# A change to a kernel

A Trainium2 kernel in raw Bass. Each change is traced through the code before it is run; then its result is given, and at the end why.

## The inputs

From the reference program:

~~~python
kernel_name = 'mk_sandwich_d1_jaxref_r8_631e5f'
~~~

The reference program's inputs, by name, type and shape:

~~~text
L0_attn_x: float32 [4, 512, 256]
L0_attn_Wq1: float32 [256, 128]
L0_attn_Wq2: float32 [128, 512]
L0_attn_Wk1: float32 [256, 128]
L0_attn_Wk2: float32 [128, 512]
L0_attn_Wv: float32 [256, 512]
L0_attn_Wo: float32 [512, 256]
L0_attn_norm_w: float32 [512]
L0_ffn_W1: float32 [6, 1024, 256]
L0_ffn_B1: float32 [6, 1024]
L0_ffn_W2: float32 [6, 256, 1024]
L0_ffn_B2: float32 [6, 256]
L0_ffn_LN_G: float32 [5, 256]
L0_ffn_LN_B: float32 [5, 256]
~~~

## The kernel

This version passes the check below.

~~~python
import numpy as np
import concourse.bass as bass
from concourse import mybir
from contextlib import ExitStack
NT = 4
NB = 6
TOK = 512
TAIL = 2
LAG = 3
RING = 4
EARLY = 2
XR = 4
HR = 4
SR = 2
EPS_LN = 1e-5
EPS_RMS = 1e-6
A_AT = [0.0, 20.4, 55.5, 91.9]
A_LONG = [22.0, 31.5, 43.7, 43.1]
F_AT = 50.01
W_AT = 10.46
F_MIX = 5.97
F_STEP = 2.62
LASTS = {"sync": 0.1, "scalar": 0.55, "vector": 0.6, "gpsimd": 1.2, "tensor": 1.29,
         "_st": 0.34, "_mv": 0.08, "_nm": 0.33, "_rs": 0.96, "_ve": 0.17, "ri": 0.96, "a": 0.34,
         "ms": 0.07, "pev": 0.4, "turn": 0.86, "zk": 0.65, "zq": 0.65, "rms": 0.8, "q": 4.7,
         "mulg": 0.69, "addb": 0.69, "addb2": 0.69, "x1": 0.69, "wp_hi": 0.95, "wp_lo": 1.2, "wv_lo": 2.3,
         "wo_lo": 2.3, "wo_scaled": 1.9, "fin0": 0.34, "fin1": 0.69}
HOP = 0.21
LAND = 2.1
RATE = 3e5
def arrange(queues, ring_free, slot_free, moved):
    todo = {e: sorted(q, key=lambda o: (o[0], o[1])) for e, q in queues.items()}
    order = {e: [] for e in queues}
    clock = {e: 0.0 for e in queues}
    ends, issued = {}, set()
    banks, bank_of, prior = [None] * (RING + EARLY), {}, {}
    shut = set()
    slots, slot_of = [None] * XR, {}
    wire = 0.0
    def lasts(e, done):
        if done is None:
            return LASTS[e] if e != "gpsimd" else 0.69
        return LASTS.get(done[0], LASTS.get(done[0][-3:], LASTS[e]))
    def free(places, freed_by, but=()):
        found = None
        for i, who in enumerate(places):
            if i in but:
                continue
            if who is None:
                at = 0.0
            elif freed_by[who] in ends:
                at = ends[freed_by[who]] + HOP
            else:
                continue
            if found is None or at < found[0]:
                found = (at, i)
        return found
    def start(e, o):
        t = clock[e]
        for w in o[2]:
            if w[0] == "after":
                if w[1] not in issued:
                    return None
            elif w[0] == "ring":
                f = free(banks, ring_free, shut)
                if f is None:
                    return None
                t = max(t, f[0])
                if w[1][0] == "turn" and w[1][1:3] not in slot_of:
                    f = free(slots, slot_free)
                    if f is None:
                        return None
            elif w[0] == "slot":
                if w[1:] not in slot_of:
                    return None
            elif w[0] == "claim":
                f = free(banks[w[1]:w[1] + 1], ring_free)
                if f is None:
                    return None
                t = max(t, f[0])
            elif w in ends:
                t = max(t, ends[w] + HOP)
            else:
                return None
        return t
    while any(todo.values()):
        best = None
        for e, q in todo.items():
            pick = None
            for o in (q[:1] if e == "sync" else q[:160]):
                t = start(e, o)
                if t is None:
                    continue
                rank = (max(t, clock[e] + 0.05), o[0], o[1])
                if pick is None or rank < pick[0]:
                    pick = (rank, t, o)
            if pick and (best is None or pick[1] < best[1]):
                best = (e, *pick[1:])
        assert best, [(e, q[0][0], q[0][4]) for e, q in todo.items() if q]
        e, t, o = best
        done = o[4]
        for w in o[2]:
            if w[0] == "ring":
                i = free(banks, ring_free, shut)[1]
                prior["ring", done] = banks[i] and ring_free[banks[i]]
                banks[i] = done
                bank_of[done] = i
                if done[0] == "turn" and done[1:3] not in slot_of:
                    i = free(slots, slot_free)[1]
                    prior["slot", *done[1:3]] = slots[i] and slot_free[slots[i]]
                    slots[i] = done[1:3]
                    slot_of[done[1:3]] = i
            elif w[0] == "claim":
                prior[w] = banks[w[1]] and ring_free[banks[w[1]]]
                shut.add(w[1])
        clock[e] = t + (0.1 if done in moved else lasts(e, done))
        if done:
            issued.add(done)
            ends[done] = clock[e]
            if done in moved:
                wire = max(wire, clock[e]) + moved[done] / RATE
                ends[done] = wire + LAND
        todo[e].remove(o)
        order[e].append(o)
    return order, bank_of, slot_of, prior
def f_key(g):
    return F_AT + F_MIX * min(g, 16) + F_STEP * max(g - 16, 0)
def sandwich(nc, x, wq1, wk1, wq2, wk2, wv, wo, nw, w1, b1, w2, b2, lng, lnb, ident_in, out):
    f32 = mybir.dt.float32
    f32r = mybir.dt.float32r
    ALU = mybir.AluOpType
    ACT = mybir.ActivationFunctionType
    ctx = ExitStack()
    with ctx:
        def sb(name, shape, dt=f32):
            return ctx.enter_context(nc.sbuf_tensor(name, shape, dt))
        X = sb("X", [128, NT, 4, 256])
        R = sb("R", [128, NT, 4, 256])
        XH = sb("XH", [128, XR, 2, TOK], f32r)
        XL = sb("XL", [128, XR, 2, TOK], f32r)
        WH = sb("WH", [128, 2, 4096], f32r)
        WL = sb("WL", [128, 2, 4096], f32r)
        STG = sb("STG", [128, SR, 1024])
        HF = sb("HF", [128, 3, TOK])
        HH = sb("HH", [128, HR, TOK], f32r)
        HL = sb("HL", [128, HR, TOK], f32r)
        GB = sb("GB", [128, 2, 3, 256])
        B20 = GB[:, 1, 2, :]
        FB = sb("FB", [128, TOK])
        AB = sb("AB", [128, 2, TOK])
        KB = sb("KB", [128, 2, TOK])
        QB = sb("QB", [128, 4, TOK])
        SB = sb("SB", [128, 4, TOK])
        UH = sb("UH", [128, 2, TOK], f32r)
        UL = sb("UL", [128, 2, TOK], f32r)
        OH = sb("OH", [128, 2, TOK], f32r)
        OL = sb("OL", [128, 2, TOK], f32r)
        B1 = sb("B1", [128, NB * 8])
        NW = sb("NW", [128, 4])
        ID = sb("ID", [128, 128])
        ONE = sb("ONE", [128, 1])
        WARM = sb("WARM", [128, 1])
        QU = sb("QU", [128, 1])
        MH = sb("MH", [128, 4])
        ST = sb("ST", [128, NT, 4, 6])
        MV = sb("MV", [128, NT, 4, 2])
        VE = sb("VE", [128, NT, 4])
        RS = sb("RS", [128, NT, 4])
        MS = sb("MS", [128, NT, 4])
        RI = sb("RI", [128, NT, 4])
        BK = [ctx.enter_context(nc.psum_tensor(f"BK{i}", [128, TOK], f32)) for i in range(8)]
        PA = [BK[6], BK[7]]
        ACC = [[BK[4], BK[5]], [BK[6], BK[7]]]
        queues = {e: [] for e in ("sync", "scalar", "vector", "gpsimd", "tensor")}
        sems, place = {}, {}
        ring_free, slot_free = {}, {}
        bank_of, slot_of, moved = {}, {}, {}
        def op(engine, key, waits, emit, done=None, step=1):
            queues[engine].append((key, len(queues[engine]), waits, emit, done, step))
        def product(key, waits, emit, done, freed):
            ring_free[done] = freed
            op("tensor", key, [*waits, ("ring", done)], lambda e: emit(e, bank_of[done]), done)
        def load(key, dst, src, name, waits=(), engine="sync"):
            moved[name] = 4 * int(np.prod(dst.shape))
            op(engine, key, waits, lambda e: e.dma_start(dst, src), name, 16)
        AW = {"q1": 0, "k1": 256, "q2": 512, "k2": 1024, "v": 1536, "o": 2560}
        raw = {"q1": R[:, 3, 0, :], "k1": R[:, 3, 1, :],
               "q2": R[:, 3, 2:4, :].rearrange("p a n -> p (a n)"),
               "k2": R[:, 2, 0:2, :].rearrange("p a n -> p (a n)"),
               "v": R[:, 1, :, :].rearrange("p a n -> p (a n)"),
               "o": STG[:, 0, :]}
        size = {"q1": 256, "k1": 256, "q2": 512, "k2": 512, "v": 1024, "o": 1024}
        srcs = {"q1": wq1, "k1": wk1, "q2": wq2, "k2": wk2, "v": wv, "o": wo}
        for c in range(4):
            load(-100 + c, X[:, 0, c, :], x[0][:, c, :], (f"ldx0{c}",),
                 engine="sync" if c % 2 == 0 else "scalar")
        for w, key in (("q1", -97), ("k1", -96), ("q2", -93), ("k2", -92), ("v", -91)):
            load(key, raw[w], srcs[w], ("ldw_" + w,), engine="scalar" if w in ("q1", "k1") else "sync")
        load(-95, ID[:, :], ident_in, ("ldid",))
        for t in range(1, NT):
            load(-80 + t, X[:, t, :, :], x[t], (f"ldx{t}",))
        load(-85, NW[:, :], nw, ("ldnw",))
        load(-84, raw["o"], srcs["o"], ("ldw_o",))
        load(-70, B1[:, :], b1, ("ldb1",))
        load(-69, B20, b2[0:1, :].to_broadcast([128, 256]), ("ldb2",))
        op("vector", -100, [], lambda e: e.memset(ONE[:, :], 1.0), ("one",))
        op("gpsimd", -100, [], lambda e: e.memset(MH[:, :], -0.5), ("mhalf",))
        op("gpsimd", -99, [], lambda e: e.memset(QU[:, :], 0.25), ("quarter",))
        op("scalar", -98, [("one",)], lambda e: e.activation(WARM[:, :], ONE[:, :], ACT.Silu), ("warm",))
        def split(key, src, hi, lo, name, ready, hi_waits=(), lo_waits=(), lo_engine="gpsimd"):
            op("scalar", key, [*ready, *hi_waits],
               lambda e: e.activation(hi, src, ACT.Copy), (name + "_hi",))
            op(lo_engine, key + 0.5, [(name + "_hi",), *ready, *lo_waits],
               lambda e: e.tensor_tensor(lo, src, hi.bitcast(f32), ALU.subtract), (name + "_lo",))
        for w, key in (("q1", -60), ("k1", -59), ("q2", -12.6), ("k2", -12.4), ("v", -12.2)):
            a = AW[w]
            split(key, raw[w], WH[:, 1, a:a + size[w]], WL[:, 1, a:a + size[w]], "w" + w,
                  [("ldw_" + w,)], lo_engine="vector" if w in ("q1", "k1") else "gpsimd")
        op("gpsimd", -2, [("ldw_o",), ("ldnw",)],
           lambda e: e.tensor_tensor(STG[:, 0, :].rearrange("p (m n) -> p m n", m=4),
                                     STG[:, 0, :].rearrange("p (m n) -> p m n", m=4),
                                     NW[:, :].unsqueeze(2).to_broadcast([128, 4, 256]), ALU.mult),
           ("wo_scaled",))
        split(0.5, raw["o"], WH[:, 1, 2560:3584], WL[:, 1, 2560:3584], "wo", [("wo_scaled",)])
        def piece(p):
            b, i = (p - 1) // 4, (p - 1) % 4
            src = (w1 if i < 2 else w2)[b][:, (i % 2) * 1024:(i % 2) * 1024 + 1024]
            return b, i, src, 1024 * i
        for p in range(1, 1 + 4 * NB):
            b, i, src, a = piece(p)
            if b == 0:
                key = W_AT + 9.0 * i
            else:
                key = f_key(32 * (b - 1)) + 12.0 + 14.0 * i
                if b == 1:
                    key = A_AT[3] + A_LONG[3] + 8.0 + 12.0 * i
            slot = p % SR
            freed = []
            if p >= SR:
                prev = p - SR
                freed = [("wo_lo",)] if prev == 0 else [("wp_lo", prev, 0), ("wp_lo", prev, 1)]
            load(key - 12 if b else -60 + i, STG[:, slot, :], src, (f"ldp{slot}", p), freed)
            if b == 0:
                free = []
            elif b == 1:
                free = [("proj", NT - 1, 3)]
            else:
                free = [("mm2", 4 * (b - 2) + 3, 7)]
            hi, lo = WH[:, b % 2, a:a + 1024], WL[:, b % 2, a:a + 1024]
            op("scalar", key, [(f"ldp{slot}", p), *free],
               lambda e, hi=hi, slot=slot: e.activation(hi, STG[:, slot, :], ACT.Copy), ("wp_hi", p))
            for h in range(2):
                part = slice(512 * h, 512 * h + 512)
                op("gpsimd", key + 1.5 + 2 * h, [("wp_hi", p), (f"ldp{slot}", p), *free],
                   lambda e, hi=hi, lo=lo, slot=slot, part=part: e.tensor_tensor(
                       lo[:, part], STG[:, slot, part], hi[:, part].bitcast(f32), ALU.subtract),
                   ("wp_lo", p, h))
        for b in range(NB - 1):
            key = -10.0 if b == 0 else f_key(24) if b == 1 else f_key(32 * (b - 1)) + 20
            free = [("addb2", 4 * b - 1)] if b else []
            for i, v in enumerate((lng[b:b + 1, :], lnb[b:b + 1, :], b2[b + 1:b + 2, :])):
                load(key + 0.01 * i, GB[:, b % 2, i, :], v.to_broadcast([128, 256]), (f"ldg{b % 2}", b, i), free)
        def stats(key, name, t, src, ready, gap=0.0):
            for c in range(4):
                op("vector", key + gap * c, [w for w in ready(c)],
                   lambda e, c=c: e.bn_stats(ST[:, t, c, :], src[:, c, :]), (name + "_st", t, c))
            for c in range(4):
                op("vector", key + gap * 4 + 0.01 * c, [(name + "_st", t, c)],
                   lambda e, c=c: e.bn_aggr(MV[:, t, c, :], ST[:, t, c, :]), (name + "_mv", t, c))
            op("gpsimd", key + gap * 4 + 0.5, [(name + "_mv", t, 3)],
               lambda e: e.tensor_scalar(VE[:, t, :], MV[:, t, :, 1], EPS_LN, 1.0, ALU.add, ALU.mult),
               (name + "_ve", t))
            op("gpsimd", key + gap * 4 + 0.6, [(name + "_ve", t), ("mhalf",)],
               lambda e: e.tensor_tensor(RS[:, t, :], VE[:, t, :], MH[:, :], ALU.pow),
               (name + "_rs", t))
        def norm(key, name, t, dst, src, gap=0.0, extra=()):
            for c in range(4):
                op("vector", key + gap * c, [(name + "_rs", t), *extra],
                   lambda e, c=c: e.tensor_scalar(dst[:, c, :], src[:, c, :], MV[:, t, c, 0:1],
                                                  RS[:, t, c:c + 1], ALU.subtract, ALU.mult),
                   (name + "_nm", t, c))
        def turn(key, name, t, ready, last_use, gap=1.2):
            slot_free[name, t] = last_use
            for k in range(2):
                def tr(e, bank, k=k):
                    for c in range(4):
                        m = e.transpose(bank[:, c * 128:(c + 1) * 128], R[:, t, c, k * 128:(k + 1) * 128], ID[:, :])
                    return m
                ev = ("turn", name, t, k)
                product(key + gap * k, [*ready, ("ldid",)], tr, ev, ("xlo", name, t, k))
                op("scalar", key + gap * k + 0.8, [ev, ("slot", name, t)],
                   lambda e, k=k, ev=ev: e.activation(XH[:, slot_of[name, t], k, :], bank_of[ev][:, :], ACT.Copy),
                   ("xhi", name, t, k))
                op("vector", key + gap * k + 1.5, [("xhi", name, t, k), ("slot", name, t)],
                   lambda e, k=k, ev=ev: e.tensor_tensor(XL[:, slot_of[name, t], k, :], bank_of[ev][:, :],
                                                         XH[:, slot_of[name, t], k, :].bitcast(f32), ALU.subtract),
                   ("xlo", name, t, k))
        def xt(name, t, k):
            return XH[:, slot_of[name, t], k, :], XL[:, slot_of[name, t], k, :]
        def mm3(e, dst, pairs, first=True, last=True, fresh=None):
            todo = []
            for (sh, sl), (mh, ml) in pairs:
                todo += [(sl, mh), (sh, ml), (sh, mh)]
            for i, (s, m) in enumerate(todo):
                r = e.matmul(dst, s, m, start=first and i == 0, stop=last and i == len(todo) - 1)
            return r
        def w_att(name, a, n):
            a += AW[name]
            return WH[:, 1, a:a + n], WL[:, 1, a:a + n]
        for t in range(NT):
            A, LONG = A_AT[t], A_LONG[t]
            x_in = (lambda c: [(f"ldx0{c}",)]) if t == 0 else (lambda c, t=t: [(f"ldx{t}",)])
            stats(A - 16, "l1", t, X[:, t], x_in, 0.5)
            raw_done = {0: [], 1: [("wv_lo",)], 2: [("wk2_lo",)], 3: [("wq1_lo",), ("wk1_lo",), ("wq2_lo",)]}[t]
            norm(A - 11, "l1", t, R[:, t], X[:, t], 0.5, raw_done)
            turn(A - 7.5, "l1", t, [("l1_nm", t, 3)], ("v", t, 3))
            for q in range(2):
                w = ("q1", "k1")[q]
                ev = ("u", t, q)
                def up(e, bank, w=w, t=t):
                    return mm3(e, bank[:, :], [(w_att(w, 128 * k, 128), xt("l1", t, k)) for k in range(2)])
                product(A - 3 + q, [("xlo", "l1", t, 1), (f"w{w}_lo",)], up, ev, ("ulo", t, q))
                ufree = [] if t < 1 else [("zq" if q == 0 else "zk", t - 1, 3)]
                op("scalar", A - 2 + q, [ev, *ufree],
                   lambda e, q=q, ev=ev: e.activation(UH[:, q, :], bank_of[ev][:, :], ACT.Copy), ("uhi", t, q))
                op("vector", A - 1.4 + q, [("uhi", t, q), *ufree],
                   lambda e, q=q, ev=ev: e.tensor_tensor(UL[:, q, :], bank_of[ev][:, :],
                                                         UH[:, q, :].bitcast(f32), ALU.subtract), ("ulo", t, q))
            for m in range(4):
                ev = ("zq", t, m)
                product(A + 0.8 * m, [("ulo", t, 0), ("wq2_lo",)] + ([("after", ("v", t - 1, 3))] if t else []),
                        lambda e, bank, m=m: mm3(e, bank[:, :], [(w_att("q2", 128 * m, 128), (UH[:, 0, :], UL[:, 0, :]))]),
                        ev, ("zc", t, m))
                used = [(n, t - 1, m) for n in ("osq", "ohi", "olo")] if t else []
                op("vector", A + 0.9 + 0.8 * m, [ev, *used],
                   lambda e, m=m, ev=ev: e.tensor_copy(QB[:, m, :], bank_of[ev][:, :]), ("zc", t, m))
            def silu(e):
                for m in range(4):
                    r = e.activation(QB[:, m, :], QB[:, m, :], ACT.Silu)
                return r
            op("scalar", A + 4.5, [("zc", t, m) for m in range(4)], silu, ("q", t))
            for m in range(4):
                M = A + 2.0 + (LONG - 2) / 4 * m
                i = 4 * t + m
                p = i % 2
                def before(name, d=2, i=i):
                    return [(name, (i - d) // 4, (i - d) % 4)] if i >= d else []
                zk, v = ("zk", t, m), ("v", t, m)
                product(M, [("ulo", t, 1), ("wk2_lo",)],
                        lambda e, bank, m=m: mm3(e, bank[:, :], [(w_att("k2", 128 * m, 128), (UH[:, 1, :], UL[:, 1, :]))]),
                        zk, ("t1", t, m))
                product(M + 1.0, [("xlo", "l1", t, 1), ("wv_lo",), ("after", zk)],
                        lambda e, bank, m=m, t=t: mm3(e, bank[:, :], [(w_att("v", 512 * k + 128 * m, 128), xt("l1", t, k))
                                                                      for k in range(2)]),
                        v, ("kv", t, m))
                ab, kb, qb, hb = AB[:, p, :], KB[:, p, :], QB[:, m, :], SB[:, m, :]
                op("scalar", M + 1.0, [zk, *before("t2", 1)],
                   lambda e, zk=zk: e.activation(FB[:, :], bank_of[zk][:, :], ACT.Tanh, scale=0.5), ("t1", t, m))
                op("scalar", M + 1.7, [("t1", t, m), ("quarter",), *before("scan")],
                   lambda e, kb=kb: e.activation(kb, FB[:, :], ACT.Tanh, scale=0.25, bias=QU[:, :]), ("t2", t, m))
                op("vector", M + 2.4, [("t2", t, m), *before("scan")],
                   lambda e, ab=ab, kb=kb: e.tensor_scalar(ab, kb, 0.5, 0.5, ALU.mult, ALU.add), ("a", t, m))
                op("vector", M + 3.3, [v, ("a", t, m)],
                   lambda e, kb=kb, v=v: e.scalar_tensor_tensor(kb, kb, -1.0, bank_of[v][:, :], ALU.add, ALU.mult),
                   ("kv", t, m))
                op("vector", M + 4.8, [("kv", t, m), ("a", t, m)] + ([("rms", t - 1)] if t else []),
                   lambda e, ab=ab, kb=kb, hb=hb: e.tensor_tensor_scan(hb, ab, kb, 0.0, ALU.mult, ALU.add),
                   ("scan", t, m))
                op("gpsimd", M + 6.0, [("scan", t, m), ("q", t)],
                   lambda e, qb=qb, hb=hb: e.tensor_tensor(qb, qb, hb, ALU.mult), ("o", t, m))
                op("scalar", M + 7.4, [("o", t, m), *before("proj")],
                   lambda e, qb=qb, p=p: e.activation(OH[:, p, :], qb, ACT.Copy), ("ohi", t, m))
                op("scalar", M + 8.0, [("o", t, m)],
                   lambda e, qb=qb, hb=hb: e.activation(hb, qb, ACT.Square), ("osq", t, m))
                op("vector", M + 8.1, [("o", t, m), ("ohi", t, m), *before("proj")],
                   lambda e, qb=qb, p=p: e.tensor_tensor(OL[:, p, :], qb, OH[:, p, :].bitcast(f32), ALU.subtract),
                   ("olo", t, m))
                def proj(e, p=p, m=m):
                    wh, wl = w_att("o", 256 * m, 256)
                    for c in range(4):
                        oh, ol = (h[:, p, c * 128:(c + 1) * 128] for h in (OH, OL))
                        dst = PA[c // 2][:, (c % 2) * 256:(c % 2) * 256 + 256]
                        for i, (s, w) in enumerate(((ol, wh), (oh, wl), (oh, wh))):
                            r = e.matmul(dst, s, w, start=(m == 0 and c % 2 == 0 and i == 0),
                                         stop=(m == 3 and i == 2), skip_group_check=True)
                    return r
                op("tensor", M + 8.8, [("olo", t, m), ("ohi", t, m), ("wo_lo",)]
                   + ([("after", ("proj", t, m - 1))] if m else [("pev", t - 1, 3)] if t else []), proj, ("proj", t, m))
            for m in range(1, 4):
                op("gpsimd", A + 2.0 + (LONG - 2) / 4 * m + 8.6,
                   [("osq", t, m), ("osq", t, 0) if m == 1 else ("ssum", t, m - 1)],
                   lambda e, m=m: e.tensor_tensor(SB[:, 0, :], SB[:, 0, :], SB[:, m, :], ALU.add), ("ssum", t, m))
            def rms(e, bank):
                for c in range(4):
                    r = e.matmul(bank[:, c:c + 1], SB[:, 0, c * 128:(c + 1) * 128], ONE[:, :],
                                 start=(c == 0), stop=True, skip_group_check=True)
                return r
            Z = M + 9.5
            product(Z, [("ssum", t, 3), ("one",)], rms, ("rms", t), ("ms", t))
            op("vector", Z + 0.3, [("rms", t)],
               lambda e, t=t: e.tensor_scalar(MS[:, t, :], bank_of["rms", t][:, 0:4], 0.25 / 512, EPS_RMS,
                                              ALU.mult, ALU.add), ("ms", t))
            op("gpsimd", Z + 0.5, [("ms", t), ("mhalf",)],
               lambda e, t=t: e.tensor_tensor(RI[:, t, :], MS[:, t, :], MH[:, :], ALU.pow), ("ri", t))
            for c in range(4):
                op("vector", Z + 1.6 + 0.3 * c, [("ri", t), *(("proj", t, m) for m in range(4)), ("turn", "l1", t, 1)],
                   lambda e, t=t, c=c: e.tensor_scalar(R[:, t, c, :], PA[c // 2][:, (c % 2) * 256:(c % 2) * 256 + 256],
                                                       RI[:, t, c:c + 1], -0.5, ALU.mult, ALU.mult), ("pev", t, c))
            stats(Z + 3, "l2", t, R[:, t], lambda c, t=t: [("pev", t, c)], 0.4)
            norm(Z + 6.5, "l2", t, R[:, t], R[:, t], 0.3)
            for c in range(4):
                op("gpsimd", Z + 7.5 + 0.6 * c, [("l2_nm", t, c)],
                   lambda e, t=t, c=c: e.tensor_tensor(X[:, t, c, :], X[:, t, c, :], R[:, t, c, :], ALU.add),
                   ("x1", t, c))
            stats(Z + 9, "l3", t, X[:, t], lambda c, t=t: [("x1", t, c)], 0.4)
            norm(Z + 13.5, "l3", t, R[:, t], X[:, t], 0.3)
            turn(Z + 15, "l3", t, [("l3_nm", t, 3)], ("mm1", t, 7))
            for c in range(4):
                op("gpsimd", Z + 17.5 + 0.01 * c, [("turn", "l3", t, 1)],
                   lambda e, t=t, c=c: e.tensor_tensor(R[:, t, c, :], R[:, t, c, :], B20, ALU.add),
                   ("addb2", t) if c == 3 else None)
        for n in range(4 * NB):
            b, t = n // 4, n % 4
            src = "l3" if b == 0 else f"f{b - 1}"
            acc = 0 if n < 2 else (n + 1) % 2
            for j in range(8):
                g = 8 * n + j
                K = f_key(g)
                def at(name, d, g=g):
                    return [(name, (g - d) // 8, (g - d) % 8)] if g >= d else []
                ev = ("mm1", n, j)
                if j == 0:
                    steps2 = []
                def mm1(e, bank, b=b, t=t, j=j, src=src):
                    return mm3(e, bank[:, :], [((WH[:, b % 2, 1024 * k + 128 * j:1024 * k + 128 * j + 128],
                                                 WL[:, b % 2, 1024 * k + 128 * j:1024 * k + 128 * j + 128]),
                                                xt(src, t, k)) for k in range(2)])
                product(K, [("xlo", src, t, 1), *(("wp_lo", 1 + 4 * b + i, h) for i in range(2) for h in range(2))], mm1, ev, ("ghi", n, j))
                hf, hs = g % 3, g % HR
                bias = B1[:, 8 * b + j:8 * b + j + 1]
                op("scalar", K + 1.5, [("mm1", n, j), *at("hlo", 3), ("ldb1",)],
                   lambda e, ev=ev, hf=hf, bias=bias: e.activation(HF[:, hf, :], bank_of[ev][:, :], ACT.Gelu, bias=bias),
                   ("gf", n, j))
                op("scalar", K + 2.2, [("mm1", n, j), *at("mm2", HR)],
                   lambda e, ev=ev, hs=hs, bias=bias: e.activation(HH[:, hs, :], bank_of[ev][:, :], ACT.Gelu, bias=bias),
                   ("ghi", n, j))
                op("vector", K + 2.9, [("gf", n, j), ("ghi", n, j), *at("mm2", HR)],
                   lambda e, hf=hf, hs=hs: e.tensor_tensor(HL[:, hs, :], HF[:, hf, :], HH[:, hs, :].bitcast(f32),
                                                           ALU.subtract), ("hlo", n, j))
                def mm2(e, b=b, n=n, j=j, hs=hs, acc=acc, chunks=range(4)):
                    a = 2048 + 256 * j
                    wh, wl = WH[:, b % 2, a:a + 256], WL[:, b % 2, a:a + 256]
                    for c in chunks:
                        oh, ol = (h[:, hs, c * 128:(c + 1) * 128] for h in (HH, HL))
                        dst = ACC[acc][c // 2][:, (c % 2) * 256:(c % 2) * 256 + 256]
                        for i, (s, w) in enumerate(((ol, wh), (oh, wl), (oh, wh))):
                            r = e.matmul(dst, s, w, start=(j == 0 and c % 2 == 0 and i == 0),
                                         stop=(j == 7 and i == 2), skip_group_check=True)
                    return r
                steps2.append(mm2)
                free = [("after", ("mm2", n, j - 1))]
                if j == 0:
                    free = ([("claim", RING + i) for i in range(EARLY)] if n == 0 else [("y", 0, 1)] if n == 1 else
                            [("pev", NT - 1, 3)] if n == 2 else [("y", 1, 1)] if n == 3 else [("y", n - 2, 1)])
                if n == 4 * NB - 1 and j >= 8 - TAIL:
                    continue
                op("tensor", f_key(g + LAG) + 1.3, [("hlo", n, j), ("ghi", n, j), *(("wp_lo", 3 + 4 * b + i, h) for i in range(2) for h in range(2)), *free],
                   mm2, ("mm2", n, j))
            E = f_key(8 * n + 7 + LAG) + 3.0
            if n == 4 * NB - 1:
                for h in range(2):
                    def both(e, h=h):
                        for f in steps2[8 - TAIL:]:
                            r = f(e, chunks=(2 * h, 2 * h + 1))
                        return r
                    op("tensor", E - 2 + h, [*(x for j in range(8 - TAIL, 8) for x in (("hlo", n, j), ("ghi", n, j))),
                                             ("after", ("mm2", n, 7 - TAIL))], both, ("end", h))
            for h in range(2):
                op("vector", E + 0.7 * h, [("end", h) if n == 4 * NB - 1 else ("mm2", n, 7), ("addb2", n)],
                   lambda e, n=n, t=t, h=h, acc=acc: e.tensor_tensor(
                       R[:, t, 2 * h:2 * h + 2, :].rearrange("p a n -> p (a n)"), ACC[acc][h][:, :],
                       R[:, t, 2 * h:2 * h + 2, :].rearrange("p a n -> p (a n)"), ALU.add), ("y", n, h))
            name = f"f{b}"
            sp = 1.0 if n < 4 * NB - 4 else 0.3 if n < 4 * NB - 1 else 0.0
            stats(E + 1.5 * sp, name, t, R[:, t], lambda c, n=n: [("y", n, c // 2)], 1.3 * sp)
            norm(E + 9 * sp, name, t, R[:, t], R[:, t], 1.3 * sp)
            if b < NB - 1:
                for i, (nm, o) in enumerate((("mulg", ALU.mult), ("addb", ALU.add))):
                    for c in range(4):
                        wait = ([("ldg%d" % (b % 2), b, 2), (name + "_nm", t, c)] if i == 0 else [("mulg", n, c)])
                        op("gpsimd", E + 14 + 3 * i + 0.5 * c, wait,
                           lambda e, t=t, c=c, b=b, i=i, o=o: e.tensor_tensor(R[:, t, c, :], R[:, t, c, :],
                                                                              GB[:, b % 2, i, :], o), (nm, n, c))
                turn(E + 20, name, t, [("addb", n, 3)], ("mm1", n + 4, 7), 2.6)
                for c in range(4):
                    op("gpsimd", E + 24 + 0.5 * c, [("turn", name, t, 1)],
                       lambda e, t=t, c=c, b=b: e.tensor_tensor(R[:, t, c, :], R[:, t, c, :],
                                                                GB[:, b % 2, 2, :], ALU.add),
                       ("addb2", n + 4) if c == 3 else None)
            else:
                for c in range(4):
                    eng = "gpsimd" if c % 2 else "vector"
                    op(eng, E + 5 + 0.01 * c, [(name + "_nm", t, c)],
                       lambda e, t=t, c=c: e.tensor_tensor(R[:, t, c, :], R[:, t, c, :], X[:, t, c, :], ALU.add),
                       (f"fin{c % 2}", t, c))
                    load(E + 6 + 0.01 * c, out[t][:, c, :], R[:, t, c, :], ("stored", t, c), [(f"fin{c % 2}", t, c)])
        op("sync", 1e9, [("stored", NT - 1, 3)], lambda e: None)
        order, banks, slots, prior = arrange(queues, ring_free, slot_free, moved)
        bank_of.update((d, BK[i]) for d, i in banks.items())
        slot_of.update(slots)
        owner = {}
        for e, q in order.items():
            for key, _, waits, emit, done, step in q:
                if done is None:
                    continue
                s = done[0]
                if s not in sems:
                    sems[s] = [ctx.enter_context(nc.semaphore("s_" + s)), 0]
                    owner[s] = e
                assert owner[s] == e, s
                sems[s][1] += step
                place[done] = sems[s][1]
        def resolve(w):
            return prior[w] if w[0] in ("ring", "slot", "claim") else None if w[0] == "after" else w
        def issue(eng, name):
            seen = {}
            for key, _, waits, emit, done, step in order[name]:
                for w in waits:
                    w = resolve(w)
                    if w is None:
                        continue
                    s, v = w[0], place[w]
                    if seen.get(s, 0) < v:
                        seen[s] = v
                        eng.wait_ge(sems[s][0], v)
                last = emit(eng)
                if done is not None:
                    last.then_inc(sems[done[0]][0], step)
        block = ctx.enter_context(nc.Block())
        @block.sync
        def _(eng):
            issue(eng, "sync")
        @block.scalar
        def _(eng):
            issue(eng, "scalar")
        @block.vector
        def _(eng):
            issue(eng, "vector")
        @block.gpsimd
        def _(eng):
            issue(eng, "gpsimd")
        @block.tensor
        def _(eng):
            issue(eng, "tensor")
def kernel(**inputs):
    import concourse.bacc as bacc
    from concourse.bass_utils import run_bass_kernel_spmd
    a = {k[3:]: np.asarray(v) for k, v in inputs.items()}
    feat = {
        "x": a["attn_x"].reshape(4, 4, 128, 256).transpose(0, 2, 1, 3),
        "wq1": a["attn_Wq1"].reshape(2, 128, 128).transpose(1, 0, 2).reshape(128, 256),
        "wk1": a["attn_Wk1"].reshape(2, 128, 128).transpose(1, 0, 2).reshape(128, 256),
        "wq2": a["attn_Wq2"],
        "wk2": a["attn_Wk2"],
        "wv": a["attn_Wv"].reshape(2, 128, 512).transpose(1, 0, 2).reshape(128, 1024),
        "wo": a["attn_Wo"].reshape(4, 128, 256).transpose(1, 0, 2).reshape(128, 1024),
        "nw": a["attn_norm_w"].reshape(4, 128).T,
        "w1": a["ffn_W1"].transpose(0, 2, 1).reshape(6, 2, 128, 1024).transpose(0, 2, 1, 3).reshape(6, 128, 2048),
        "b1": a["ffn_B1"].reshape(6, 8, 128).transpose(2, 0, 1).reshape(128, 48),
        "w2": a["ffn_W2"].transpose(0, 2, 1).reshape(6, 8, 128, 256).transpose(0, 2, 1, 3).reshape(6, 128, 2048),
        "b2": a["ffn_B2"],
        "lng": a["ffn_LN_G"],
        "lnb": a["ffn_LN_B"],
        "ident": np.eye(128, dtype=np.float32),
    }
    nc = bacc.Bacc("TRN2", target_bir_lowering=False, num_devices=1)
    arrays, args = {}, []
    for name, v in feat.items():
        v = np.ascontiguousarray(v)
        arrays[f"in_{name}"] = v
        args.append(nc.dram_tensor(f"in_{name}", v.shape, mybir.dt.from_np(v.dtype), kind="ExternalInput").ap())
    out = nc.dram_tensor("out_0", (4, 128, 4, 256), mybir.dt.float32, kind="ExternalOutput").ap()
    sandwich(nc, *args, out)
    r = run_bass_kernel_spmd(nc, [arrays], core_ids=[0])
    got = np.asarray(r.results[0]["out_0"])
    return got.transpose(0, 2, 1, 3).reshape(4, 512, 256)
~~~

## The check

Each version is built for the chip and then run in the instruction-level simulator with its race detector on. The run must end, and the outputs must be finite and agree with the reference within bounds. A version can fail by a data race, a semaphore race, a deadlock, NaN or inf, wrong values, a read of memory that it has not written, or a refusal by the build. The simulator fills memory that was never written with NaN and refuses most reads of bytes that still belong to an earlier tile.

## Change 1, to the kernel above

~~~diff
--- before.py
+++ after.py
@@ -5,13 +5,14 @@
 NT = 4
 NB = 6
 TOK = 512
-TAIL = 2
+TAIL = 4
 LAG = 3
 RING = 4
 EARLY = 2
 XR = 4
 HR = 4
 SR = 2
+SPIN = 17
 EPS_LN = 1e-5
 EPS_RMS = 1e-6
 A_AT = [0.0, 20.4, 55.5, 91.9]
@@ -24,7 +25,7 @@
          "_st": 0.34, "_mv": 0.08, "_nm": 0.33, "_rs": 0.96, "_ve": 0.17, "ri": 0.96, "a": 0.34,
          "ms": 0.07, "pev": 0.4, "turn": 0.86, "zk": 0.65, "zq": 0.65, "rms": 0.8, "q": 4.7,
          "mulg": 0.69, "addb": 0.69, "addb2": 0.69, "x1": 0.69, "wp_hi": 0.95, "wp_lo": 1.2, "wv_lo": 2.3,
-         "wo_lo": 2.3, "wo_scaled": 1.9, "fin0": 0.34, "fin1": 0.69}
+         "wo_lo": 2.3, "spin": 6.0, "idle_in": 0.5, "ua": 0.9, "u": 0.46, "_ng": 0.2, "_ct": 0.42, "wo_scaled": 1.9, "fin0": 0.34, "fin1": 0.69}
 HOP = 0.21
 LAND = 2.1
 RATE = 3e5
@@ -37,6 +38,8 @@
     shut = set()
     slots, slot_of = [None] * XR, {}
     wire = 0.0
+    def kept(who):
+        return shut | set(range(RING, RING + EARLY)) if who[0] == "mm1" else shut
     def lasts(e, done):
         if done is None:
             return LASTS[e] if e != "gpsimd" else 0.69
@@ -62,7 +65,7 @@
                 if w[1] not in issued:
                     return None
             elif w[0] == "ring":
-                f = free(banks, ring_free, shut)
+                f = free(banks, ring_free, kept(w[1]))
                 if f is None:
                     return None
                 t = max(t, f[0])
@@ -101,7 +104,7 @@
         done = o[4]
         for w in o[2]:
             if w[0] == "ring":
-                i = free(banks, ring_free, shut)[1]
+                i = free(banks, ring_free, kept(done))[1]
                 prior["ring", done] = banks[i] and ring_free[banks[i]]
                 banks[i] = done
                 bank_of[done] = i
@@ -206,6 +209,12 @@
         op("vector", -100, [], lambda e: e.memset(ONE[:, :], 1.0), ("one",))
         op("gpsimd", -100, [], lambda e: e.memset(MH[:, :], -0.5), ("mhalf",))
         op("gpsimd", -99, [], lambda e: e.memset(QU[:, :], 0.25), ("quarter",))
+        op("gpsimd", -98, [], lambda e: e.memset(OH[:, 0, :].bitcast(f32), 1.0), ("idle_in",))
+        def spin(e):
+            for i in range(SPIN):
+                r = e.matmul(PA[1][:, :], OH[:, 0, 0:128], OH[:, 0, :], start=True, stop=True)
+            return r
+        op("tensor", -100, [("idle_in",)], spin, ("spin",))
         op("scalar", -98, [("one",)], lambda e: e.activation(WARM[:, :], ONE[:, :], ACT.Silu), ("warm",))
         def split(key, src, hi, lo, name, ready, hi_waits=(), lo_waits=(), lo_engine="gpsimd"):
             op("scalar", key, [*ready, *hi_waits],
@@ -215,7 +224,7 @@
         for w, key in (("q1", -60), ("k1", -59), ("q2", -12.6), ("k2", -12.4), ("v", -12.2)):
             a = AW[w]
             split(key, raw[w], WH[:, 1, a:a + size[w]], WL[:, 1, a:a + size[w]], "w" + w,
-                  [("ldw_" + w,)], lo_engine="vector" if w in ("q1", "k1") else "gpsimd")
+                  [("ldw_" + w,)], lo_waits=[("l1_nm", 0, 3)], lo_engine="vector" if w in ("q1", "k1") else "gpsimd")
         op("gpsimd", -2, [("ldw_o",), ("ldnw",)],
            lambda e: e.tensor_tensor(STG[:, 0, :].rearrange("p (m n) -> p m n", m=4),
                                      STG[:, 0, :].rearrange("p (m n) -> p m n", m=4),
@@ -317,14 +326,25 @@
             for q in range(2):
                 w = ("q1", "k1")[q]
                 ev = ("u", t, q)
-                def up(e, bank, w=w, t=t):
-                    return mm3(e, bank[:, :], [(w_att(w, 128 * k, 128), xt("l1", t, k)) for k in range(2)])
-                product(A - 3 + q, [("xlo", "l1", t, 1), (f"w{w}_lo",)], up, ev, ("ulo", t, q))
+                half = ("ua", t, q)
+                def up_hi(e, bank, w=w, t=t):
+                    for k in range(2):
+                        (wh, wl), (xh, xl) = w_att(w, 128 * k, 128), xt("l1", t, k)
+                        e.matmul(bank[:, :], wl, xh, start=(k == 0), stop=False)
+                        r = e.matmul(bank[:, :], wh, xh, start=False, stop=False)
+                    return r
+                def up_lo(e, w=w, t=t, half=half):
+                    for k in range(2):
+                        (wh, wl), (xh, xl) = w_att(w, 128 * k, 128), xt("l1", t, k)
+                        r = e.matmul(bank_of[half][:, :], wh, xl, start=False, stop=(k == 1))
+                    return r
+                product(A - 3 + q, [("xhi", "l1", t, 1), (f"w{w}_lo",)], up_hi, half, ("ulo", t, q))
+                op("tensor", A - 2.9 + q, [("xlo", "l1", t, 1), ("after", half)], up_lo, ev)
                 ufree = [] if t < 1 else [("zq" if q == 0 else "zk", t - 1, 3)]
                 op("scalar", A - 2 + q, [ev, *ufree],
-                   lambda e, q=q, ev=ev: e.activation(UH[:, q, :], bank_of[ev][:, :], ACT.Copy), ("uhi", t, q))
+                   lambda e, q=q, half=half: e.activation(UH[:, q, :], bank_of[half][:, :], ACT.Copy), ("uhi", t, q))
                 op("vector", A - 1.4 + q, [("uhi", t, q), *ufree],
-                   lambda e, q=q, ev=ev: e.tensor_tensor(UL[:, q, :], bank_of[ev][:, :],
+                   lambda e, q=q, half=half: e.tensor_tensor(UL[:, q, :], bank_of[half][:, :],
                                                          UH[:, q, :].bitcast(f32), ALU.subtract), ("ulo", t, q))
             for m in range(4):
                 ev = ("zq", t, m)
@@ -419,6 +439,30 @@
                 op("gpsimd", Z + 17.5 + 0.01 * c, [("turn", "l3", t, 1)],
                    lambda e, t=t, c=c: e.tensor_tensor(R[:, t, c, :], R[:, t, c, :], B20, ALU.add),
                    ("addb2", t) if c == 3 else None)
+        def last_tile(E, n, t, acc):
+            for c in range(4):
+                K = E + 1.4 * c
+                op("vector", K, [("end", c), ("addb2", n)],
+                   lambda e, c=c: e.tensor_tensor(R[:, t, c, :], ACC[acc][c // 2][:, (c % 2) * 256:(c % 2) * 256 + 256],
+                                                  R[:, t, c, :], ALU.add), ("yl", c))
+                op("vector", K + 0.4, [("yl", c)], lambda e, c=c: e.bn_stats(ST[:, t, c, :], R[:, t, c, :]), ("z_st", c))
+                op("vector", K + 0.5, [("z_st", c)], lambda e, c=c: e.bn_aggr(MV[:, t, c, :], ST[:, t, c, :]), ("z_mv", c))
+                op("gpsimd", K + 0.8, [("z_mv", c)],
+                   lambda e, c=c: e.tensor_scalar(VE[:, t, c:c + 1], MV[:, t, c, 1:2], EPS_LN, 1.0, ALU.add, ALU.mult),
+                   ("z_ve", c))
+                op("gpsimd", K + 0.9, [("z_ve", c), ("mhalf",)],
+                   lambda e, c=c: e.tensor_tensor(RS[:, t, c:c + 1], VE[:, t, c:c + 1], MH[:, 0:1], ALU.pow),
+                   ("z_rs", c))
+                op("scalar", K + 0.8, [("z_mv", c)],
+                   lambda e, c=c: e.activation(MS[:, t, c:c + 1], MV[:, t, c, 0:1], ACT.Copy, scale=-1.0), ("z_ng", c))
+                op("scalar", K + 0.9, [("z_ng", c)],
+                   lambda e, c=c: e.activation(HF[:, c % 2, 256 * (c // 2):256 * (c // 2) + 256], R[:, t, c, :],
+                                               ACT.Identity, bias=MS[:, t, c:c + 1]), ("z_ct", c))
+                op("vector", K + 2.0, [("z_ct", c), ("z_rs", c)],
+                   lambda e, c=c: e.scalar_tensor_tensor(R[:, t, c, :], HF[:, c % 2, 256 * (c // 2):256 * (c // 2) + 256],
+                                                         RS[:, t, c:c + 1], X[:, t, c, :], ALU.mult, ALU.add),
+                   ("fin0", t, c))
+                load(K + 3, out[t][:, c, :], R[:, t, c, :], ("stored", t, c), [("fin0", t, c)])
         for n in range(4 * NB):
             b, t = n // 4, n % 4
             src = "l3" if b == 0 else f"f{b - 1}"
@@ -468,15 +512,17 @@
                    mm2, ("mm2", n, j))
             E = f_key(8 * n + 7 + LAG) + 3.0
             if n == 4 * NB - 1:
-                for h in range(2):
-                    def both(e, h=h):
+                for c in range(4):
+                    def both(e, c=c):
                         for f in steps2[8 - TAIL:]:
-                            r = f(e, chunks=(2 * h, 2 * h + 1))
+                            r = f(e, chunks=(c,))
                         return r
-                    op("tensor", E - 2 + h, [*(x for j in range(8 - TAIL, 8) for x in (("hlo", n, j), ("ghi", n, j))),
-                                             ("after", ("mm2", n, 7 - TAIL))], both, ("end", h))
+                    op("tensor", E - 2 + 0.5 * c, [*(x for j in range(8 - TAIL, 8) for x in (("hlo", n, j), ("ghi", n, j))),
+                                                   ("after", ("mm2", n, 7 - TAIL))], both, ("end", c))
+                last_tile(E, n, t, acc)
+                continue
             for h in range(2):
-                op("vector", E + 0.7 * h, [("end", h) if n == 4 * NB - 1 else ("mm2", n, 7), ("addb2", n)],
+                op("vector", E + 0.7 * h, [("mm2", n, 7), ("addb2", n)],
                    lambda e, n=n, t=t, h=h, acc=acc: e.tensor_tensor(
                        R[:, t, 2 * h:2 * h + 2, :].rearrange("p a n -> p (a n)"), ACC[acc][h][:, :],
                        R[:, t, 2 * h:2 * h + 2, :].rearrange("p a n -> p (a n)"), ALU.add), ("y", n, h))
~~~

### Trace

1. The hunks in diff order:
   - `TAIL` goes from 2 to 4, and `SPIN = 17` and new `LASTS` entries are added.
   - `kept` keeps `mm1` products out of ring banks 4 and 5.
   - A gpsimd memset of `OH[:, 0, :]` signals `idle_in`. A tensor op `spin` writes `PA[1]` (BK7).
   - The `lo` half of five weight splits gains a wait on `("l1_nm", 0, 3)`.
   - The `u` product is split into `ua` (takes a ring bank, waits on `xhi`) and `u` (waits on `xlo`).
   - `last_tile` adds the `yl`, `z_*` and `fin0` steps for n = 23.
   - The tail matmuls become four ops `("end", c)`, one per 256-column chunk, in BK4/BK5.

2. `TAIL = 4` and the HH/HL slots. For n = 23 the ops with j = 4..7 hit `continue`, so `mm2` exists for j = 0..3, g = 184..187. `ghi` and `hlo` at g = 188..191 wait on `at("mm2", HR)` with HR = 4, which names exactly 184..187. Slots g % 4 for j = 4..7 are 0, 1, 2, 3, so all four stay live until `end`. `("after", ("mm2", n, 7 - TAIL))` names j = 3, which is issued. No missing name and no slot reuse.

3. `steps2[8 - TAIL:]` is evaluated when the op is emitted. Is `steps2` still the list of n = 23? It is reassigned at j == 0 of each n, and 23 is the last n, so it holds eight functions and the slice gives j = 4..7. `c=c` is bound. The start flag fires only at j == 0, so no tail matmul clears bits, and stop falls at j = 7. The sums are right.

4. `kept`. For `mm1` the blocked set is `shut` plus {4, 5}, leaving banks 0..3. Each is released by a `ghi`, `ulo`, `xlo` or similar event. Both the test in `start` and the choice afterwards use `kept` on the same tuple (`w[1]` equals `done`), so they agree. `claim` then finds banks 4 and 5 held only by attention products, which end. No cycle appears.

5. `spin`. Its input is written by the gpsimd memset, and `[("idle_in",)]` orders that first. BK7 is outside ring banks 0..5. The next BK7 writer is `proj`, also on tensor, and its first matmul has start set, clearing the bits. The first write of `OH[:, 0, :]` after the memset is `("ohi", 0, 0)`, which waits on `o`, after `scan`, after `kv`, after `v`, a tensor product issued behind `spin`. The Trainium skill states that matmuls start and complete in program order, so the reads are over by then. Reading 1.0 through the f32r view is finite. The skill does not say that such a producer is refused.

6. `lo_waits=[("l1_nm", 0, 3)]`. Does this close a loop? `norm` at t = 0 has `raw_done[0] = []`, and its inputs are the `ldx0c` loads and the stats. Nothing there needs a weight split. `l1_nm` at t = 1 needs `wv_lo`, which needs only t = 0. No loop.

7. `ua` and `u`. `up_hi` reads WL, WH and XH: it waits on `xhi` k = 1, behind k = 0 on ScalarE's FIFO, and on `w.._lo`, which follows the hi part. It does not touch XL. `up_lo` reads XL after `xlo` k = 1, whose predecessor k = 0 is earlier on vector. The pair accumulates six products per bank as before: one start at k = 0 of `up_hi`, one stop at k = 1 of `up_lo`. The bank belongs to `ua` and is released by `ulo`, after both readers. Those readers use `bank_of[half]`, and `uhi` waits on `u`, not `ua`. This closes.

8. `last_tile` memory. HF: `z_ct` writes slots 0 and 1 after `z_mv`, `yl` and `end`, and `end` waited on every `hlo` that reads HF. The halves for c = 0..3 are (0,0), (1,0), (0,256), (1,256), all disjoint. `z_rs` waits on `z_ve`, `z_ct` on `z_ng`, and `fin0` on `z_ct` and `z_rs`, so R is overwritten after its last read. The store waits on `fin0`.

9. `last_tile` semaphores. `fin0` stays on vector, matching the earlier owner for even c; `fin1` is unused for this tile. `stored` keys E+3, 4.4, 5.8, 7.2 follow the earlier tiles on sync, so `("stored", 3, 3)` still has the full total, 16 × 16 = 256. `y` of n = 23 is named by nobody. Each new semaphore has one owner.

10. The chunked `end` and its reader. For n = 23, `acc = (23 + 1) % 2 = 0`, so `ACC[0]` is BK4 and BK5. The destination is `ACC[acc][c // 2][:, (c % 2) * 256:...]`: c = 0 is BK4 columns 0..255, c = 1 is BK4 columns 256..511, and c = 2, 3 divide BK5 likewise. The tensor queue holds end 0, end 1, end 2, end 3, all with the same waits, and each is 4 × 3 = 12 matmuls of 256 columns.

11. When does vector read? `op("vector", K, [("end", c), ("addb2", n)]` with c = 0 waits only for the first end increment, then reads BK4 columns 0..255 across 128 partitions. Is anything holding end 1 back until that read finishes? Its waits are `hlo`, `ghi` and an `after`, which resolves to None; there is no wait on `yl`. Is anything holding `yl` 0 until end 1 finishes? `addb2` of n = 23 concerns R long before. So TensorE writes BK4 columns 256..511 while VectorE reads the same bank in all four quadrants.

12. Do disjoint columns save it? The Trainium skill's PSUM page says that two engines on one bank and quadrant collide even at different columns, with an error raised and wrong reads, and that guarding goes by bank and quadrant. The old code split by h: end 0 covered both chunks of BK4, and `y` h = 0 waited for it while end 1 wrote BK5. That separation is gone. The same happens with c = 2 against end 3 in BK5. Twelve 256-column matmuls last over a microsecond and the read starts about a semaphore hop after end 0, so overlap is expected on practically any schedule.

13. Weighing: spin, the weight waits, the split `u`, the ring exclusion and the tail slots all close. The standing fault is the unordered TensorE write and VectorE read of BK4, then BK5. The byte ranges are disjoint, so only bank-level tracking reports it; values would otherwise be correct. The forecast is a race in the form of a PSUM bank conflict.

Verdict before the run: it fails with a data race (chance of passing: 27 in 100).

### Result

The version failed with a data race.

~~~text
PsumBankConflict: PSUM bank conflict (core 0): DVE READ(BK4) and the earlier PE WRITE(BK4) both use PSUM bank 4, partitions 0-31, and nothing orders them: the earlier instruction is PE instruction #4121 and engine DVE is only synchronized with PE instructions through #4109.
Prior Instruction I-9143 :  PE Matmult out=[dt.float32@BK4_set+256:[[512, 128], [1, 256]]] in=[dt.float32r@WH_set+7936:[[8192, 128], [1, 256]], dt.float32r@HH_set+1664:[[2048, 128], [1, 128]]] start_tensor_calc=False stop_tensor_calc=True tile_size=(128, 128) tile_position=(0, 0)  update:S[s_end]++1
Current Instruction I-3496 : DVE TensorTensor wait:S[s_addb2]>=24 out=[dt.float32@R_set+3072:[[4096, 128], [1, 256]]] in=[dt.float32@BK4_set:[[512, 128], [1, 256]], dt.float32@R_set+3072:[[4096, 128], [1, 256]]] op=AluOpType.add  update:S[s_yl]++1
~~~

## Trying a fix

Steps 10 to 12 found this. `s_yl` is the first chunk's add, reading BK4 columns 0..255 after PE #4109, the last matmul of end 0; #4121, at `BK4_set+256`, is the last of end 1. Each read needs its bank's final `end`.

~~~diff
--- before.py
+++ after.py
@@ -443,5 +443,5 @@
             for c in range(4):
                 K = E + 1.4 * c
-                op("vector", K, [("end", c), ("addb2", n)],
+                op("vector", K, [("end", c | 1), ("addb2", n)],
                    lambda e, c=c: e.tensor_tensor(R[:, t, c, :], ACC[acc][c // 2][:, (c % 2) * 256:(c % 2) * 256 + 256],
                                                   R[:, t, c, :], ALU.add), ("yl", c))
~~~

`c | 1` gives 1, 1, 3, 3, so BK4 is read after end 1 and BK5 after end 3, the last TensorE writes to them; end 2 and end 3 touch only BK5. The `end` ops wait on no `yl`, so no loop forms, and the counts stay 2 and 4 of four. The schedule of the last tile may shift and uncover an unordered pair, but its steps name their producers. The failure came at the kernel's end, so little lies hidden. Chance of passing: 93 in 100.

The patched version passed the check.

The run confirms that the change passes once each read follows the last TensorE write to its bank; it was not run on a chip. The patch cures the fault and adds only the order that shared banks need. It gives up the overlap of chunk 0's add with end 1 and chunk 2's with end 3; the four `end` ops stay. No run tested the BK5 wait alone. Another place to mend is the placement: a bank for each chunk.

## Why change 1 failed

The deciding rule is in the message (same bank, same partitions, unordered) and in the Trainium skill's PSUM page: guard by bank × quadrant, not by address. In the passing kernel `chunks=(2 * h, 2 * h + 1)` finished a whole bank before its read. A chip would be harmed on overlap: the page reports the collision error and wrong reads, even at disjoint columns.

The trace in hindsight. The forecast before the first run was right. Steps 10 to 12 decided it: the shared bank, the lone `("end", c)` wait, the missing hold on end 1, and the earlier split by h.

Step 13 is false for a chip in "values would otherwise be correct": the PSUM page gives wrong reads even at disjoint columns.

The failing run reported the BK4 pair only. The c = 2 read against end 3 in BK5 follows from the same lines, but that run stopped before it. The patched version keeps the parts closed in steps 2 to 9, and the check found no fault in them.

To carry over. When a drain of PSUM is split finer than before, check that the chunks TensorE may still be writing lie in another bank or quadrant than the chunk being read, or that a wait orders the write and the read; disjoint columns of one bank do not separate them.
